# A change to a kernel

A Trainium2 kernel in raw Bass. Each change is traced through the code before it is run; then its result is given, and at the end why.

## The inputs

From the reference program:

~~~python
kernel_name = 'mk_xattn_ffn_d1_seqx_r4_ed9e60'
~~~

The reference program's inputs, by name, type and shape:

~~~text
x: float32 [2, 1024, 256]
ctx_1024: float32 [2, 154, 256]
L0_xattn_Wq: float32 [16, 256, 16]
L0_xattn_bq: float32 [16, 16]
L0_xattn_Wk: float32 [16, 256, 16]
L0_xattn_bk: float32 [16, 16]
L0_xattn_Wv: float32 [16, 256, 16]
L0_xattn_bv: float32 [16, 16]
L0_xattn_Wo: float32 [256, 256]
L0_xattn_bo: float32 [256]
L0_ffn_router_w: float32 [8, 256]
L0_ffn_w1: float32 [8, 1024, 256]
L0_ffn_w2: float32 [8, 256, 1024]
~~~

## The kernel

This version passes the check below. Parts that the changes do not touch are left out, as marked.

~~~python
import numpy as np
import concourse.bass as bass
from concourse import mybir
from contextlib import ExitStack, nullcontext
B, S, D = 2, 1024, 256
KEYS = 154
HEADS, DK = 16, 16
E, HID = 8, 1024
TOK = B * S
P = 128
TILES = TOK // P
KC = D // P
REM = KEYS - P
GH = P // DK
GROUPS = HEADS // GH
QUADS = HEADS // 4
SLOTS = (2 * TOK + E * (P - 1)) // P
ROW = D + 2
PICKS = 2 * TILES
HJ = HID // P
WB = KC * HID + HJ * D
VW = HEADS * 32 + QUADS * 64
EPS = 1e-5
# ... lines 24 to 30 stand in the diff
        def sb(name, shape, dt=fp32):
            return ctx.enter_context(nc.sbuf_tensor(name, shape, dt))
        def sem(name):
            return ctx.enter_context(nc.semaphore(name))
        id_sb = sb("id_sb", [P, P])
        mask_sb = sb("mask_sb", [P, GH])
        before_sb = sb("before_sb", [P, P])
        before_bf = sb("before_bf", [P, P], bf16)
        ones_bf = sb("ones_bf", [P, P], bf16)
        em8_sb = sb("em8_sb", [P, E])
        count_sb = sb("count_sb", [P, P])
        tilecode_sb = sb("tilecode_sb", [P, PICKS])
        lane_sb = sb("lane_sb", [P, 1])
# ... lines 44 to 55 left out
        KB = sb("KB", [P, 2 * 2 * WB], f32r)
        WS = KB[:, :].rearrange("p (e s w) -> p e s w", e=2, s=2)
# ... lines 58 to 74 left out
        wraw = big[:, 0:WB]
# ... lines 76 to 92 left out
        OT = sb("OT", [P, 2, GROUPS, P])
# ... lines 94 to 110 left out
        r_rank = sb("r_rank", [P, TILES + 1, E])
        r_i = sb("r_i", [P, E], i32)
        r_i2 = sb("r_i2", [P, E], i32)
        r_n = sb("r_n", [P, E])
        r_p = sb("r_p", [P, 2, 4 + E])
        r_st = sb("r_st", [P, E])
        r_base = sb("r_base", [P, E])
        r_pos = sb("r_pos", [P, 2, TILES])
        pos_i = sb("pos_i", [P, PICKS], i32)
# ... lines 120 to 129 stand in the diff
        tok_i = sb("tok_i", [P, SLOTS], i32)
        t_cmp = sb("t_cmp", [1, SLOTS + 1, E])
        t_e = sb("t_e", [1, SLOTS + 1])
        t_sum = sb("t_sum", [1, SLOTS])
        t_pair = sb("t_pair", [1, SLOTS], i32)
        t_val = sb("t_val", [1, SLOTS])
        t_first = sb("t_first", [1, SLOTS + 3])
        t_short = sb("t_short", [1, SLOTS + 1])
        t_tmp = sb("t_tmp", [1, SLOTS])
        t_used = sb("t_used", [1, 1], i32)
        t_split = sb("t_split", [1, SLOTS], i32)
        XG = big[:, WB:WB + 4 * ROW].rearrange("p (u c) -> p u c", u=4)
        xgT = sb("xgT", [P, 2, 2, KC, P], f32r)
        wrow = sb("wrow", [P, 4, 4])
        gtok = sb("gtok", [P, 4], i32)
        rowtok = sb("rowtok", [P, 4], i32)
# ... lines 146 to 149 left out
        ps_s = [ctx.enter_context(nc.psum_tensor(f"ps_s{u}", [P, 2, 512], fp32)) for u in range(2)]
        ps_t = [ctx.enter_context(nc.psum_tensor(f"ps_t{u}", [P, 512], fp32)) for u in range(2)]
        ps_a = ctx.enter_context(nc.psum_tensor("ps_a", [P, 512], fp32))
        ps_c = ctx.enter_context(nc.psum_tensor("ps_c", [P, 512], fp32))
        ld_k, ld_v, ld_q, ld_w, ld_c, ld_x0, ld_x1 = (sem(n) for n in
            ("ld_k", "ld_v", "ld_q", "ld_w", "ld_c", "ld_x0", "ld_x1"))
        zero_made, zero_stored, wts_made, wts_stored = (sem(n) for n in ("zero_made", "zero_stored", "wts_made", "wts_stored"))
        const_made, v_zeroed, p_zeroed = sem("const_made"), sem("v_zeroed"), sem("p_zeroed")
        bq_made = sem("bq_made")
        k_psum, k_made, kt_hi, kt_lo, kb_made, kb1_made = (sem(n) for n in
            ("k_psum", "k_made", "kt_hi", "kt_lo", "kb_made", "kb1_made"))
        kg1_made = sem("kg1_made")
        v_psum, v_made = sem("v_psum"), sem("v_made")
        st1_made, mv1_made, var1_made, rstd1_made = (sem(n) for n in ("st1_made", "mv1_made", "var1_made", "rstd1_made"))
        xn_made, xnT_psum, xnT_made = sem("xn_made"), sem("xnT_psum"), sem("xnT_made")
        q_psum, qf_made, q_hi_made, q_split = sem("q_psum"), sem("qf_made"), sem("q_hi_made"), sem("q_split")
        s_psum, mx_made, diff_made, p_made, pr_made = (sem(n) for n in ("s_psum", "mx_made", "diff_made", "p_made", "pr_made"))
        t_psum, t_made = sem("t_psum"), sem("t_made")
        half_made, fold_made, den_made, rec_made, rden_made = (sem(n) for n in
            ("half_made", "fold_made", "den_made", "rec_made", "rden_made"))
        pv_psum, rT_psum, rT_made, OT_made = (sem(n) for n in ("pv_psum", "rT_psum", "rT_made", "OT_made"))
        xb_made, wo_psum, x1_made = sem("xb_made"), sem("wo_psum"), sem("x1_made")
        vcur_made = [sem(f"vcur_made{u}") for u in range(2)]
        x1_stored = [sem(f"x1_stored{u}") for u in range(2)]
        xr_stored = [sem(f"xr_stored{u}") for u in range(2)]
# ... lines 175 to 182 stand in the diff
            ("xgT_psum", "xgT_made", "gtok_made", "wr1", "wrow_made"))
        up_psum, hid_made, hidT_psum, hidT_hi, hidT_lo, xgT_hi = (sem(n) for n in
            ("up_psum", "hid_made", "hidT_psum", "hidT_hi", "hidT_lo", "xgT_hi"))
        down_psum, ys_made, added = sem("down_psum"), sem("ys_made"), sem("added")
        dve_passed, pool_passed = sem("dve_passed"), sem("pool_passed")
        block = ctx.enter_context(nc.Block())
        LOOP0, LOOP1 = 4, TILES - 2
        def steps(eng, step):
            for t in range(LOOP0):
# ... lines 192 to 197 left out
        HALVES = 2
        WH = WB // HALVES
        FF_LOOP = 2 * TOK // P
        def ff_slots(eng, slot):
# ... lines 202 to 206 left out
            for s in range(FF_LOOP, SLOTS):
                with if_used(eng, s):
                    slot(s, s % 4, s // 4, lambda d, s=s: s + d < SLOTS)
        def block_keys(eng, b, g, made, parts=(0, 1)):
            for part in parts:
                kb = (kb_hi, kb_lo)[part]
                src = KTr[:, part, g, b * KEYS:(b + 1) * KEYS].bitcast(fp32)
                eng.tensor_tensor(kb[:, b, g, :, :], src.unsqueeze(1).to_broadcast([P, GH, KEYS]),
                                  mask_sb[:, :].unsqueeze(2).to_broadcast([P, GH, KEYS]), ALU.mult).then_inc(made, 1)
# ... lines 216 to 222 left out
        def read_used(eng):
            used[eng] = eng.value_load(t_used[0:1, 0:1], min_val=FF_LOOP, max_val=SLOTS)
        @block.sync
        def _(sp):
# ... lines 227 to 232 left out
            sp.dma_start(bv_sb[:, :], bv.unsqueeze(0).to_broadcast([P, D])).then_inc(ld_v, 16)
            sp.dma_start(before_sb[:, :], before).then_inc(ld_c, 16)
            sp.dma_start(em8_sb[:, :], em8).then_inc(ld_c, 16)
            sp.dma_start(count_sb[:, :], count).then_inc(ld_c, 16)
            sp.dma_start(tilecode_sb[:, :], tilecode).then_inc(ld_c, 16)
            sp.dma_start(lane_sb[:, :], lane).then_inc(ld_c, 16)
            sp.wait_ge(zero_made, 1)
            sp.dma_start(rows[TOK:TOK + P, :], zero[:, :]).then_inc(zero_stored, 16)
            sp.dma_start(out[TOK:TOK + P, :], zero[:, 0:D]).then_inc(zero_stored, 16)
            sp.wait_ge(v_made, B * 6)
            def step(t, u, i, has):
                if has(0):
                    if not isinstance(t, int) or t >= 2:
                        sp.wait_ge(pv_psum, t - 1)
                    src = V_all[:, t // (TILES // B), :] if isinstance(t, int) else \
                        V_all[:, bass.ds(t // (TILES // B), 1), :].squeeze(1)
                    sp.dma_start(V_cur[:, u, :], src).then_inc(vcur_made[u], 16)
# ... lines 250 to 257 left out
            for e in range(E):
                if e == 1:
                    sp.wait_ge(wts_made, 1)
                    sp.dma_start(rows[0:TOK, D:D + 2].rearrange("(t p) c -> p t c", p=P), wts[:, :, :],
                                 allow_slow_non_contiguous=True).then_inc(wts_stored, 16)
                    for u in range(2):
                        sp.wait_ge(xg_loaded[u], 16)
                if e:
                    sp.wait_ge(w_lo, HALVES * e)
                sp.dma_start(wraw, wexp[e]).then_inc(w_loaded, 16)
        @block.gpsimd
        def _(pool):
            pool.memset(ones_bf[:, :], 1.0).then_inc(const_made, 1)
            pool.memset(half_sb[:, :], -0.5).then_inc(const_made, 1)
            pool.memset(zero[:, :], 0.0).then_inc(zero_made, 1)
# ... lines 273 to 278 stand in the diff
                    pool.sem_inc(pool_passed, 1)
            def rstd(t, u, stats, made, rstd_made):
                pool.wait_ge(made, t + 1)
                pool.tensor_tensor(stats[:, u, 3:4], stats[:, u, 2:3], half_sb[:, :], ALU.pow).then_inc(rstd_made, 1)
            def xs_tile(t):
                return xs[:, bass.ds(t, 1), :].squeeze(1) if not isinstance(t, int) else xs[:, t, :]
            def split_q(t, u):
                pool.wait_ge(q_hi_made, t + 1)
                if not isinstance(t, int) or t >= 2:
                    wait_alone(s_psum, 4 * (t - 1))
                pool.tensor_tensor(q_lo[:, u, :, :], qf[:, u, :, :], q_hi[:, u, :, :].bitcast(fp32),
                                   ALU.subtract).then_inc(q_split, 1)
            def fold_quad(t, u, q):
# ... lines 292 to 294 left out
                heads = slice(4 * q, 4 * q + 4)
                if q or not isinstance(t, int) or t >= 1:
                    pool.wait_ge(fold_made, 5 * t + q)
                pool.tensor_tensor(half[:, :, :], pm[u][:, heads, 0:64], pm[u][:, heads, 64:128],
                                   ALU.add).then_inc(half_made, 1)
                pool.wait_ge(half_made, 4 * t + q + 1)
                pool.tensor_tensor(fold[:, u, heads, :], half[:, :, 0:32], half[:, :, 32:64],
                                   ALU.add).then_inc(fold_made, 1)
            def fold_rest(t, u):
                pool.wait_ge(pr_made, t + 1)
                pool.wait_ge(fold_made, 5 * t + 4)
                pool.tensor_tensor(fold[:, u, :, :], fold[:, u, :, :], pr[:, u, :, :], ALU.add).then_inc(fold_made, 1)
# ... lines 307 to 313 left out
            def step(t, u, i, has):
# ... lines 315 to 327 left out
                    fold_quad(t, u, 1)
                if has(2):
                    rstd(t + 2, u, mv1, var1_made, rstd1_made)
                if has(-1):
                    if not isinstance(t, int) or t >= 3:
                        pool.wait_ge(x1_made, t - 2)
                    pool.tensor_tensor(xb[:, v, :], xs_tile(t - 1), bo_sb[:, :], ALU.add).then_inc(xb_made, 1)
                if has(0):
                    fold_quad(t, u, 2)
# ... lines 337 to 353 stand in the diff
            pool.wait_ge(zero_stored, 32)
            for u in range(2):
                pool.wait_ge(xr_stored[u], 16 * TILES // 2)
            pool.wait_ge(wts_stored, 16)
            pool.wait_ge(gtok_made, 1)
            for u in range(4):
                gather(u)
            for u in range(2):
                pool.wait_ge(x1_stored[u], 16 * TILES // 2)
            def slot(s, u, i, has):
                if has(4):
                    wait_alone(gtok_made, s + 2)
                    wait_alone(xgT_made, s + 1)
                    wait_alone(wrow_made, s + 1)
                    gather(u)
                wait_alone(ys_made, s + 1)
                if not isinstance(s, int) or s >= 1:
                    wait_alone(added, 16 * s)
                pool.indirect_dma_start(out, bass.IndirectOffsetOnAxis(rowtok[:, u:u + 1], 0),
# ... lines 373 to 379 stand in the diff
        @block.scalar
        def _(act):
            def to_cols(v, ap):
                return act.dma_start(ap, v.rearrange("(g p) -> p g", p=P), allow_slow_non_contiguous=True)
            xv = x.rearrange("(t p) d -> p t d", p=P)
            act.dma_start(xs[:, 0:2, :], xv[:, 0:2, :]).then_inc(ld_x0, 16)
            act.dma_start(id_sb[:, :], ident).then_inc(ld_q, 16)
            act.dma_start(wq_sb[:, :, :], wq.rearrange("(c p) n -> p c n", p=P)).then_inc(ld_q, 16)
            to_cols(bq, bq_sb[:, :]).then_inc(ld_q, 16)
            act.dma_start(xs[:, 2:4, :], xv[:, 2:4, :]).then_inc(ld_x0, 16)
            act.dma_start(bo_sb[:, :], bo.unsqueeze(0).to_broadcast([P, D])).then_inc(ld_w, 16)
# ... lines 391 to 396 left out
            def evac_xnT(t, u):
# ... lines 398 to 400 left out
                act.activation(xnT[:, u, :, :], ps_a[:, 0:KC * P].rearrange("p (c n) -> p c n", c=KC),
                               ACT.Copy).then_inc(xnT_made, 1)
            def evac_q(t, u):
# ... lines 404 to 406 left out
                for g in range(GROUPS):
                    last = act.activation(qf[:, u, g, :], ps_a[:, D + g * P:D + (g + 1) * P], ACT.Identity,
                                          bias=bq4_sb[:, g:g + 1], scale=DK ** -0.5)
                last.then_inc(qf_made, 1)
# ... lines 411 to 413 left out
                act.activation(q_hi[:, u, :, :], qf[:, u, :, :], ACT.Copy).then_inc(q_hi_made, 1)
# ... lines 415 to 424 left out
            def evac_t(t, k, u):
# ... lines 426 to 428 left out
                act.activation(PT[:, k, :, :], ps_t[(5 * u + k) % 2][:, :].rearrange("p (a n) -> p a n", a=4),
                               ACT.Copy).then_inc(t_made, 1)
            def step(t, u, i, has):
# ... lines 432 to 446 left out
                if has(-2):
# ... lines 448 to 450 left out
                    act.activation(xn2T[:, :, :], ps_c[:, 0:KC * P].rearrange("p (c n) -> p c n", c=KC),
                                   ACT.Copy).then_inc(xn2T_made, 1)
                if has(0):
                    exp(t, u, 2)
                if has(-1):
# ... lines 456 to 458 left out
                    act.activation(rT[:, :, :], ps_a[:, D:2 * D].rearrange("p (g n) -> p g n", g=GROUPS),
                                   ACT.Copy).then_inc(rT_made, 1)
# ... lines 461 to 465 left out
            steps(act, step)
            act.wait_ge(r_shift, 1)
            act.activation(r_ex[:, :, :], r_a[:, :, :], ACT.Exp).then_inc(r_exp, 1)
            act.wait_ge(r_shift, 2)
            act.activation(r_e2[:, :], r_s[:, :], ACT.Exp).then_inc(r_exp, 1)
            def split_weights(e, par, n):
                act.wait_ge(w_loaded, 16 * e + 16)
                dst = WS[:, par, 0, n * WH:(n + 1) * WH] if isinstance(par, int) else \
                    WS[:, bass.ds(par, 1), 0, n * WH:(n + 1) * WH].squeeze(1)
# ... lines 475 to 492 stand in the diff
                act.wait_ge(hidT_psum, s + 1)
                if not isinstance(s, int) or s >= 1:
                    act.wait_ge(down_psum, s)
                for a in range(2):
                    act.activation(hidT[:, 0, 4 * a:4 * a + 4, :], ps_t[a][:, :].rearrange("p (a n) -> p a n", a=4),
                                   ACT.Copy).then_inc(hidT_hi, 1)
                if has(1):
                    with act.If(to_split > 0):
                        e = to_split % E
                        with act.If(to_split % (2 * E) >= E):
                            split_weights(e, e % 2, 0)
                        with act.If(to_split >= 2 * E):
                            split_weights(e, e % 2, 1)
# ... lines 506 to 509 left out
        def _(dve):
# ... lines 511 to 524 left out
            def add_eps(t, u, mv, mv_made, var_made):
                dve.wait_ge(mv_made, t + 1)
                dve.tensor_scalar(mv[:, u, 2:3], mv[:, u, 1:2], EPS, None, ALU.add).then_inc(var_made, 1)
            def norm1(t, u):
# ... lines 529 to 531 left out
                dve.tensor_scalar(xn[:, u, :], x_tile(t), mv1[:, u, 0:1], mv1[:, u, 3:4],
                                  ALU.subtract, ALU.mult).then_inc(xn_made, 1)
            def norm2(t, u, i):
# ... lines 535 to 538 left out
                dve.tensor_scalar(xn2[:, u, :], x1[:, u, :], mv2[:, u, 0:1], mv2[:, u, 3:4],
                                  ALU.subtract, ALU.mult).then_inc(xn2_made, 1)
# ... lines 541 to 548 left out
            for g in range(GROUPS):
                dve.tensor_scalar(KT[:, g, :], ps_s[0][:, g, 0:B * KEYS], bk_sb[:, g:g + 1], None,
                                  ALU.add).then_inc(k_made, 1)
# ... lines 552 to 554 left out
            dve.tensor_tensor(KTr[:, 1, :, :], KT, KTr[:, 0, :, :].bitcast(fp32), ALU.subtract).then_inc(kt_lo, 1)
# ... lines 556 to 560 left out
            for b in range(B):
# ... lines 562 to 565 left out
                for a in range(2):
                    dve.tensor_tensor(vm[:, :, a, DK * a:DK * a + DK], main[:, :, a, :], bvm[:, :, a, :],
                                      ALU.add).then_inc(v_made, 1)
                for j in range(4):
                    lanes = slice(32 * j, 32 * j + REM)
                    rest = ps_s[1][lanes, b, D:2 * D].rearrange("p (q j c) -> p q j c", j=4, c=DK)
                    bvr = bv_sb[lanes, :].rearrange("p (q j c) -> p q j c", j=4, c=DK)
                    dve.tensor_tensor(vr[lanes, :, DK * j:DK * j + DK], rest[:, :, j, :], bvr[:, :, j, :],
                                      ALU.add).then_inc(v_made, 1)
# ... lines 575 to 579 left out
            def maxima(t, q):
                dve.wait_ge(s_psum, 4 * t + q + 1)
                src, m = split_heads(q)
                dve.tensor_reduce(m, src, AX.X, ALU.max).then_inc(mx_made, 1)
            def shift(t, u, q):
# ... lines 585 to 587 left out
                src, m = split_heads(q)
                dst = diff[u][:, 4 * q:4 * q + 4, :].rearrange("p (b h) k -> p b h k", b=2)
                dve.tensor_tensor(dst, src, m.unsqueeze(3).to_broadcast([P, 2, 2, KEYS]),
                                  ALU.subtract).then_inc(diff_made, 1)
            def step(t, u, i, has):
# ... lines 593 to 597 left out
                if has(-2):
# ... lines 599 to 603 left out
                    dve.tensor_tensor(x1[:, u, :], ps_c[:, 0:D], xb[:, u, :], ALU.add).then_inc(x1_made, 1)
# ... lines 605 to 625 left out
                if has(-1):
                    dve.wait_ge(fold_made, 5 * t)
                    dve.tensor_reduce(den[:, :], fold[:, v, :, :], AX.X, ALU.add).then_inc(den_made, 1)
                if has(2):
                    add_eps(t + 2, u, mv1, mv1_made, var1_made)
                if has(-1):
# ... lines 632 to 636 left out
                    dve.tensor_copy(rden[:, :, :], rec[:, :].unsqueeze(2).to_broadcast([P, HEADS, DK]))\
# ... lines 638 to 644 left out
                if has(-1):
# ... lines 646 to 648 left out
                    dve.tensor_tensor(OT[:, v, :, :], ps_a[:, 0:D].rearrange("p (g n) -> p g n", g=GROUPS),
                                      rT[:, :, :], ALU.mult).then_inc(OT_made, 1)
                if has(-2):
                    dve.wait_ge(lg_psum, t - 1)
                    lt = LG[:, t - 2, :] if isinstance(t, int) else LG[:, bass.ds(t - 2, 1), :].squeeze(1)
                    dve.tensor_copy(lt, ps_c[:, 0:E]).then_inc(lg_made, 1)
            steps(dve, step)
            done = [0]
            def then(ins):
                done[0] += 1
                ins.then_inc(r_step, 1)
                dve.wait_ge(r_step, done[0])
            wide = [P, TILES, E]
            bc_t = lambda a: a.unsqueeze(2).to_broadcast(wide)
            bc_e = lambda a: a.unsqueeze(1).to_broadcast(wide)
            dve.wait_ge(lg_made, TILES)
            dve.wait_ge(ld_c, 80)
            then(dve.tensor_copy(before_bf[:, :], before_sb[:, :]))
            def top(src, m, o):
                then(dve.tensor_reduce(m, src, AX.X, ALU.max))
                then(dve.tensor_tensor(r_b[:, :, :], src, bc_t(m), ALU.is_ge))
                then(dve.tensor_tensor(r_b[:, :, :], r_b[:, :, :], bc_e(em8_sb[:, :]), ALU.mult))
                then(dve.tensor_reduce(r_c[:, :], r_b[:, :, :], AX.X, ALU.min))
                then(dve.tensor_tensor(o, bc_e(em8_sb[:, :]), bc_t(r_c[:, :]), ALU.is_equal))
            def first_tables():
                wide = [1, SLOTS + 1, E]
                then(dve.tensor_tensor(t_cmp[:, :, :], count_sb[0:1, 0:SLOTS + 1].unsqueeze(2).to_broadcast(wide),
                                       r_st[0:1, :].unsqueeze(1).to_broadcast(wide), ALU.is_ge))
                then(dve.tensor_reduce(t_e[:, :], t_cmp[:, :, :], AX.X, ALU.add))
                then(dve.scalar_tensor_tensor(t_sum[:, :], t_e[:, 1:SLOTS + 1], float(E), t_e[:, 0:SLOTS],
                                              ALU.mult, ALU.add))
                then(dve.tensor_scalar(t_pair[:, :], t_sum[:, :], -float(E + 1), None, ALU.add))
            top(LG[:, :, :], r_m1[:, :], r_o1[:, :, :])
            dve.tensor_tensor(r_a[:, :, :], LG[:, :, :], bc_t(r_m1[:, :]), ALU.subtract).then_inc(r_shift, 1)
            then(dve.scalar_tensor_tensor(r_rank[:, 0:TILES, :], r_o1[:, :, :], -3e38, LG[:, :, :], ALU.mult, ALU.add))
            top(r_rank[:, 0:TILES, :], r_m2[:, :], r_o2[:, :, :])
            dve.tensor_tensor(r_s[:, :], r_m2[:, :], r_m1[:, :], ALU.subtract).then_inc(r_shift, 1)
            then(dve.memset(r_pick[:, TILES, :], 0.0))
            dve.tensor_tensor(r_pick[:, 0:TILES, :], r_o1[:, :, :], r_o2[:, :, :], ALU.add).then_inc(pick_made, 1)
            dve.wait_ge(r_exp, 2)
            then(dve.tensor_reduce(r_c[:, :], r_ex[:, :, :], AX.X, ALU.add))
            then(dve.reciprocal(wts[:, :, 0], r_c[:, :]))
            dve.tensor_tensor(wts[:, :, 1], r_e2[:, :], wts[:, :, 0], ALU.mult).then_inc(wts_made, 1)
            dve.wait_ge(rank_psum, 1)
            then(dve.tensor_copy(r_rank[:, :, :], ps_a[:, 0:(TILES + 1) * E].rearrange("p (t e) -> p t e", e=E)))
            then(dve.tensor_scalar(r_i[:, :], r_rank[:, TILES, :], float(P - 1), None, ALU.add))
            then(dve.tensor_scalar(r_i2[:, :], r_i[:, :], 7, None, ALU.logical_shift_right))
            then(dve.tensor_scalar(r_n[:, :], r_i2[:, :], 1.0, None, ALU.max))
            then(dve.memset(r_p[:, :, :], 0.0))
            then(dve.tensor_copy(r_p[:, 0, 4:4 + E], r_n[:, :]))
            for n, d in enumerate((1, 2, 4)):
                then(dve.tensor_tensor(r_p[:, 1 - n % 2, 4:4 + E], r_p[:, n % 2, 4:4 + E],
                                       r_p[:, n % 2, 4 - d:4 + E - d], ALU.add))
            then(dve.tensor_tensor(r_st[:, :], r_p[:, 1, 4:4 + E], r_n[:, :], ALU.subtract))
            then(dve.tensor_scalar(r_base[:, :], r_st[:, :], float(P), None, ALU.mult))
            then(dve.tensor_tensor(r_a[:, :, :], r_rank[:, 0:TILES, :], bc_e(r_base[:, :]), ALU.add))
            for k, o in ((0, r_o1), (1, r_o2)):
                then(dve.tensor_tensor(r_b[:, :, :], r_a[:, :, :], o[:, :, :], ALU.mult))
                then(dve.tensor_reduce(r_pos[:, k, :], r_b[:, :, :], AX.X, ALU.add))
            then(dve.tensor_copy(pos_i[:, :], r_pos[:, :, :].rearrange("p k t -> p (k t)")))
            then(dve.tensor_scalar(slot_i[:, :], pos_i[:, :], 7, None, ALU.logical_shift_right))
            then(dve.tensor_scalar(slot_f[:, :], slot_i[:, :], 0.0, None, ALU.max))
# ... lines 711 to 716 stand in the diff
                picks = slice(8 * k, 8 * k + 8)
                dve.tensor_tensor(at_lane[:, picks, :], count_sb[:, :].unsqueeze(1).to_broadcast([P, 8, P]),
# ... lines 719 to 724 stand in the diff
                hi, lo = (WS[at + (k, slice(n * WH, (n + 1) * WH))] for k in range(2))
                if not isinstance(par, int):
                    hi, lo = hi.squeeze(1), lo.squeeze(1)
# ... lines 728 to 761 stand in the diff
                dve.wait_ge(xgT_psum, s + 1)
                if not isinstance(s, int) or s >= 2:
                    dve.wait_ge(up_psum, s - 1)
                turned = ps_c[:, 0:D].rearrange("p (c n) -> p c n", c=KC)
                dve.tensor_copy(xgT[:, u % 2, 0, :, :], turned).then_inc(xgT_hi, 1)
                if more:
                    dve.tensor_copy(gtok[:, u:u + 1], column(tok_i, s + 4)).then_inc(gtok_made, 1)
                dve.wait_ge(xgT_hi, s + 1)
                dve.tensor_tensor(xgT[:, u % 2, 1, :, :], turned, xgT[:, u % 2, 0, :, :].bitcast(fp32),
                                  ALU.subtract).then_inc(xgT_made, 1)
                if not isinstance(s, int) or s >= 4:
                    dve.wait_ge(added, 16 * (s - 3))
                dve.tensor_tensor(wrow[:, u, 0:2], XG[:, u, D:D + 2],
                                  t_k[:, :, s] if isinstance(s, int) else t_k[:, :, bass.ds(s, 1)].squeeze(2),
                                  ALU.mult).then_inc(wr1, 1)
                dve.tensor_copy(rowtok[:, u:u + 1], column(tok_i, s))
                dve.wait_ge(wr1, s + 1)
# ... lines 779 to 784 stand in the diff
                for a in range(2):
                    dve.wait_ge(hidT_hi, 2 * s + a + 1)
                    dve.tensor_tensor(hidT[:, 1, 4 * a:4 * a + 4, :], ps_t[a][:, :].rearrange("p (a n) -> p a n", a=4),
                                      hidT[:, 0, 4 * a:4 * a + 4, :].bitcast(fp32), ALU.subtract).then_inc(hidT_lo, 1)
                if has(2):
                    take_rows(s + 2, (u + 2) % 4, has(6))
                if has(1):
                    with dve.If(to_split > 0):
                        e = to_split % E
                        with dve.If(to_split % (2 * E) >= E):
                            split_weights(e, e % 2, 0)
                        with dve.If(to_split >= 2 * E):
                            split_weights(e, e % 2, 1)
                dve.wait_ge(down_psum, s + 1)
                dve.wait_ge(wrow_made, s + 1)
                if not isinstance(s, int) or s >= 2:
# ... lines 801 to 807 stand in the diff
        @block.tensor
        def _(pe):
            mm = pe.matmul
            def keep_busy(n):
                for _ in range(n):
                    mm(ps_t[0][:, :].rearrange("p (a n) -> p a n", a=4), ones_bf[:, :],
                       ones_bf[:, :].unsqueeze(1).to_broadcast([P, 4, P]), start=True, stop=True)
            pe.wait_ge(const_made, 2)
            keep_busy(12)
            pe.wait_ge(ld_k, 64)
            for g in range(GROUPS):
                for c in range(KC):
                    last = mm(ps_s[0][:, g, 0:B * KEYS], wk_sb[:, c, g * P:(g + 1) * P], ctx_sb[:, c, :],
                              start=c == 0, stop=c == KC - 1)
            last.then_inc(k_psum, 1)
            def xn_transposes(t, u):
# ... lines 824 to 826 left out
                for c in range(KC):
                    last = pe.transpose(ps_a[:, c * P:(c + 1) * P], xn[:, u, c * P:(c + 1) * P], id_sb[:, :])
                last.then_inc(xnT_psum, 1)
            def q_product(t, u):
                pe.wait_ge(xnT_made, t + 1)
                for g in range(GROUPS):
                    for c in range(KC):
                        last = mm(ps_a[:, D + g * P:D + (g + 1) * P], wq_sb[:, c, g * P:(g + 1) * P],
                                  xnT[:, u, c, :], start=c == 0, stop=c == KC - 1)
                last.then_inc(q_psum, 1)
# ... lines 837 to 839 left out
            for b in range(B):
                for c in range(KC):
                    mm(ps_s[1][:, b, 0:D], ctx_sb[:, c, b * KEYS:b * KEYS + P], wv_sb[:, c, :],
                       start=c == 0, stop=c == KC - 1)
                for c in range(KC):
                    for j in range(4):
                        last = mm(ps_s[1][32 * j:32 * j + REM, b, D:2 * D],
                                  ctx_sb[:, c, b * KEYS + P:(b + 1) * KEYS], wv_sb[:, c, :],
                                  start=c == 0, stop=c == KC - 1)
            last.then_inc(v_psum, 1)
            q_product(0, 0)
            def scores(t, u, q):
# ... lines 852 to 859 left out
                for j in range(2):
                    for k, (a, kb) in enumerate(((q_hi, kb_hi), (q_hi, kb_lo), (q_lo, kb_hi))):
# ... lines 862 to 865 left out
                        last = mm(ps_s[q % 2][:, j, 0:2 * KEYS].rearrange("p (h k) -> p h k", h=2),
                                  a[:, u, g, :], rhs, start=k == 0, stop=k == 2)
                last.then_inc(s_psum, 1)
            def p_transposes(t, k, u):
# ... lines 870 to 875 left out
                for j in range(4):
                    src = pm[u][:, 4 * k + j, :] if k < 4 else \
                        pr[:, u, 4 * j:4 * j + 4, :].rearrange("p h k -> p (h k)")
                    last = pe.transpose(ps_t[(5 * u + k) % 2][:, j * P:(j + 1) * P], src, id_sb[:, :])
                last.then_inc(t_psum, 1)
            def pv(t, u, i):
# ... lines 882 to 885 left out
                for g in range(GROUPS):
                    cols = slice(g * P, (g + 1) * P)
                    for a in range(2):
                        qd = 2 * g + a
                        mm(ps_a[64 * a:64 * a + 64, cols], V_cur[:, u, HEADS * 32 + 64 * qd:HEADS * 32 + 64 * qd + 64],
                           PT[:, 4, qd, :], start=True, stop=True, skip_group_check=True)
                    for a in range(2):
                        for r in range(4):
                            h = g * GH + 2 * r + a
                            last = mm(ps_a[32 * r:32 * r + 32, cols], V_cur[:, u, 32 * h:32 * h + 32],
                                      PT[:, h // 4, h % 4, :], start=False, stop=True, skip_group_check=True)
                last.then_inc(pv_psum, 1)
            def rec_transposes(t):
                pe.wait_ge(rden_made, t + 1)
                for g in range(GROUPS):
                    last = pe.transpose(ps_a[:, D + g * P:D + (g + 1) * P],
                                        rden[:, g * GH:(g + 1) * GH, :].rearrange("p h c -> p (h c)"), id_sb[:, :])
                last.then_inc(rT_psum, 1)
            def wo_product(t, u):
# ... lines 905 to 907 left out
                for g in range(GROUPS):
                    last = mm(ps_c[:, 0:D], OT[:, u, g, :], wo_sb[:, g, :], start=g == 0, stop=g == GROUPS - 1)
                last.then_inc(wo_psum, 1)
            def xn2_transposes(t, u):
                pe.wait_ge(xn2_made, t + 1)
                for c in range(KC):
                    last = pe.transpose(ps_c[:, c * P:(c + 1) * P], xn2[:, u, c * P:(c + 1) * P], id_sb[:, :])
                last.then_inc(xn2T_psum, 1)
            def router(t, u):
                pe.wait_ge(xn2T_made, t + 1)
                for c in range(KC):
                    last = mm(ps_c[:, 0:E], xn2T[:, c, :], rw_sb[:, c, :], start=c == 0, stop=c == KC - 1)
                last.then_inc(lg_psum, 1)
# ... lines 921 to 958 left out
            pe.wait_ge(v_made, B * 6)
            pe.wait_ge(ld_w, 48)
            steps(pe, step)
            pe.wait_ge(pick_made, 1)
            pe.wait_ge(const_made, 2)
            cols = ps_a[:, 0:(TILES + 1) * E].rearrange("p (t e) -> p t e", e=E)
            mm(cols, before_bf[:, :], r_pick[:, :, :], start=True, stop=True)
            for t in range(TILES):
                last = mm(cols[:, t + 1:TILES + 1, :], ones_bf[:, :],
# ... lines 968 to 979 stand in the diff
                pe.wait_ge(xg_loaded[u], 16 * count)
                if not isinstance(s, int) or s >= 1:
                    pe.wait_ge(xgT_made, s)
                for c in range(KC):
                    last = pe.transpose(ps_c[:, c * P:(c + 1) * P], XG[:, u, c * P:(c + 1) * P], id_sb[:, :])
                last.then_inc(xgT_psum, 1)
            w1 = WS[:, :, :, 0:KC * HID].rearrange("p e s (c h) -> p e s c h", c=KC)
            w2 = WS[:, :, :, KC * HID:WB].rearrange("p e s (j d) -> p e s j d", j=HJ)
# ... lines 988 to 995 stand in the diff
                for c in range(2):
                    for k in range(KC):
                        for n, (a, w) in enumerate(PARTS):
                            last = mm(ps_s[0][:, c, :], xgT[:, u % 2, a, k, :],
                                      w1[:, bass.ds(par, 1), w, k, 512 * c:512 * (c + 1)].squeeze(1),
                                      start=k == 0 and n == 0, stop=k == KC - 1 and n == 2)
# ... lines 1002 to 1007 stand in the diff
                for j in range(HJ):
                    for n, (a, w) in enumerate(PARTS):
                        last = mm(ps_s[1][:, u % 2, 0:D], hidT[:, a, j, :],
                                  w2[:, bass.ds(par, 1), w, j, :].squeeze(1),
# ... lines 1012 to 1021 stand in the diff
                pair = pe.value_load(table(t_pair, s), min_val=0, max_val=E * E - 1)
                e0, e1 = pair % E, pair // E
                pe.wait_ge(hid_made, s + 1)
                for j in range(HJ):
                    last = pe.transpose(ps_t[j // 4][:, (j % 4) * P:(j % 4 + 1) * P], hid[:, j * P:(j + 1) * P],
                                        id_sb[:, :])
                last.then_inc(hidT_psum, 1)
                if has(2):
                    row_transposes(s + 2, (u + 2) % 4)
                if has(1):
# ... lines 1032 to 1035 left out
def kernel(x, ctx_1024, L0_xattn_Wq, L0_xattn_bq, L0_xattn_Wk, L0_xattn_bk, L0_xattn_Wv, L0_xattn_bv,
# ... lines 1037 to 1044 left out
    data = {
        "x": laid(x).reshape(TOK, D),
# ... lines 1047 to 1060 left out
        "em8": np.broadcast_to(np.arange(E) - float(E), (P, E)).astype(np.float32),
        "count": np.broadcast_to(np.arange(P), (P, P)).astype(np.float32),
        "tilecode": np.broadcast_to(np.arange(TILES)[None] - TILES * np.array([[1], [3]]), (P, 2, TILES))
                      .reshape(P, PICKS).astype(np.float32),
# ... lines 1065 to 1071 left out
    args.append(nc.dram_tensor("result", [TOK + P, D], mybir.dt.float32, kind="ExternalOutput").ap())
    xattn_moe_kernel(nc, *args)
    r = _run(nc, [arrays], core_ids=[0])
    return r.results[0]["result"][0:TOK].reshape(B, S, D)
~~~

## The check

Each version is built for the chip and then run in the instruction-level simulator with its race detector on. The run must end, and the outputs must be finite and agree with the reference within bounds. A version can fail by a data race, a semaphore race, a deadlock, NaN or inf, wrong values, a read of memory that it has not written, or a refusal by the build. The simulator fills memory that was never written with NaN and refuses most reads of bytes that still belong to an earlier tile.

## Change 1, to the kernel above

~~~diff
--- before.py
+++ after.py
@@ -24,7 +24,7 @@
 def xattn_moe_kernel(nc, x, ctxT, wq, bq, wk, bk, wv, bv, wo, bo, rwT, wexp,
                      ident, headmask, before, em8, count, tilecode, lane, out):
     fp32, f32r = mybir.dt.float32, mybir.dt.float32r
-    bf16, i32 = mybir.dt.bfloat16, mybir.dt.int32
+    bf16, fp16, i32 = mybir.dt.bfloat16, mybir.dt.float16, mybir.dt.int32
     ALU, ACT, AX = mybir.AluOpType, mybir.ActivationFunctionType, mybir.AxisListType
     rows = nc.dram_tensor("rows", [TOK + P, ROW], fp32).ap()
     with ExitStack() as ctx:
@@ -120,10 +120,11 @@
         slot_i = sb("slot_i", [P, PICKS], i32)
         slot_f = sb("slot_f", [P, PICKS])
         lane_f = sb("lane_f", [P, PICKS])
-        at_lane = sb("at_lane", [P, PICKS, P], bf16)
-        at_slot = sb("at_slot", [P, PICKS, SLOTS], bf16)
-        coded = sb("coded", [P, PICKS, 2, SLOTS], bf16)
-        codes = sb("codes", [P, 2, SLOTS])
+        at_lane = sb("at_lane", [P, PICKS, P], fp16)
+        at_slot = sb("at_slot", [P, PICKS, SLOTS], fp16)
+        coded = sb("coded", [P, PICKS, SLOTS], fp16)
+        lane_1 = sb("lane_1", [P, 2])
+        pick_code = sb("pick_code", [P, PICKS], fp16)
         t_k = sb("t_k", [P, 2, SLOTS])
         t_a = sb("t_a", [P, SLOTS])
         t_b = sb("t_b", [P, SLOTS])
@@ -175,8 +176,9 @@
         st2_made, mv2_made, var2_made, rstd2_made, xn2_made = (sem(n) for n in ("st2_made", "mv2_made", "var2_made", "rstd2_made", "xn2_made"))
         xn2T_psum, xn2T_made, lg_psum, lg_made = (sem(n) for n in ("xn2T_psum", "xn2T_made", "lg_psum", "lg_made"))
         r_step, r_shift, r_exp, pick_made, rank_psum = (sem(n) for n in ("r_step", "r_shift", "r_exp", "pick_made", "rank_psum"))
-        at_slot_made, at_lane_made, coded_made, codes_psum, toks_made, tables_made = (sem(n) for n in
-            ("at_slot_made", "at_lane_made", "coded_made", "codes_psum", "toks_made", "tables_made"))
+        at_slot_made, at_lane_made, coded_made, codes_psum, tables_made = (sem(n) for n in
+            ("at_slot_made", "at_lane_made", "coded_made", "codes_psum", "tables_made"))
+        lane_made, code_made, pairs_made = sem("lane_made"), sem("code_made"), sem("pairs_made")
         w_loaded, w_hi, w_lo = sem("w_loaded"), sem("w_hi"), sem("w_lo")
         xg_loaded = [sem(f"xg_loaded{u}") for u in range(4)]
         xgT_psum, xgT_made, gtok_made, wr1, wrow_made = (sem(n) for n in
@@ -273,6 +275,14 @@
             pool.memset(V_all[:, :, :], 0.0).then_inc(v_zeroed, 1)
             pool.memset(pr[:, :, :, :], 0.0).then_inc(p_zeroed, 1)
             pool.wait_ge(const_made, 2)
+            pool.wait_ge(ld_c, 80)
+            pool.tensor_scalar(lane_1[:, 0:1], lane_sb[:, :], float(TOK + 1), None, ALU.add).then_inc(lane_made, 1)
+            pool.tensor_scalar(lane_1[:, 1:2], lane_sb[:, :], -1.0, -float(3 * TOK + 1), ALU.mult, ALU.add).then_inc(lane_made, 1)
+            pool.wait_ge(lane_made, 2)
+            for k in range(2):
+                picks = slice(k * TILES, (k + 1) * TILES)
+                pool.tensor_scalar(pick_code[:, picks], tilecode_sb[:, picks], float(P) * (1 - 2 * k),
+                                   lane_1[:, k:k + 1], ALU.mult, ALU.add).then_inc(code_made, 1)
             def wait_alone(s, n):
                 pool.wait_ge(s, n)
                 if not isinstance(n, int):
@@ -337,17 +347,6 @@
             pool.wait_ge(ld_w, 48)
             pool.wait_ge(ld_x1, 16)
             steps(pool, step)
-            def split_first(n):
-                pool.wait_ge(w_hi, n + 1)
-                cols = slice(n * WH, (n + 1) * WH)
-                pool.tensor_tensor(WS[:, 0, 1, cols], wraw[:, cols], WS[:, 0, 0, cols].bitcast(fp32),
-                                   ALU.subtract).then_inc(w_lo, 1)
-            split_first(0)
-            pool.wait_ge(at_slot_made, 1)
-            pool.tensor_tensor(coded[:, :, 1, :], at_slot[:, :, :],
-                               tilecode_sb[:, :].unsqueeze(2).to_broadcast([P, PICKS, SLOTS]),
-                               ALU.mult).then_inc(coded_made, 1)
-            split_first(1)
             def gather(u):
                 pool.indirect_dma_start(XG[:, u, :], None, rows,
                                         bass.IndirectOffsetOnAxis(gtok[:, u:u + 1], 0)).then_inc(xg_loaded[u], 16)
@@ -373,7 +372,7 @@
                                         ys[:, u % 2, :], None, compute_op=ALU.add).then_inc(added, 16)
                 if isinstance(s, int) and s >= FF_LOOP:
                     pool.wait_ge(added, 16 * (s + 1))
-            pool.wait_ge(tables_made, 1)
+            pool.wait_ge(pairs_made, 1)
             read_used(pool)
             ff_slots(pool, slot)
             pool.wait_ge(added, 16 * FF_LOOP)
@@ -475,18 +474,18 @@
                 act.activation(dst, wraw[:, n * WH:(n + 1) * WH], ACT.Copy).then_inc(w_hi, 1)
             for n in range(HALVES):
                 split_weights(0, 0, n)
-            act.wait_ge(at_slot_made, 1)
-            act.activation(coded[:, :, 0, :], at_slot[:, :, :], ACT.Copy, scale=lane_sb[:, 0:1]).then_inc(coded_made, 1)
             def gelu(s):
                 act.wait_ge(up_psum, s + 1)
                 if not isinstance(s, int) or s >= 1:
                     act.wait_ge(hidT_psum, s)
                 act.activation(hid.rearrange("p (c n) -> p c n", c=2), ps_s[0][:, :, :],
                                ACT.Gelu).then_inc(hid_made, 1)
+            act.wait_ge(wts_made, 1)
             act.activation(r_e2[:, 0:1], lane_sb[:, :], ACT.Gelu)
-            act.wait_ge(tables_made, 1)
+            act.wait_ge(pairs_made, 1)
             read_used(act)
             gelu(0)
+            act.wait_ge(tables_made, 1)
             def slot(s, u, i, has):
                 if has(1):
                     to_split = act.value_load(table(t_split, s), min_val=0, max_val=4 * E - 1)
@@ -711,6 +710,11 @@
             dve.tensor_tensor(at_slot[:, :, :], count_sb[:, 0:SLOTS].unsqueeze(1).to_broadcast([P, PICKS, SLOTS]),
                               slot_f[:, :].unsqueeze(2).to_broadcast([P, PICKS, SLOTS]),
                               ALU.is_equal).then_inc(at_slot_made, 1)
+            dve.wait_ge(code_made, 2)
+            dve.wait_ge(at_slot_made, 1)
+            dve.tensor_tensor(coded[:, :, :], at_slot[:, :, :],
+                              pick_code[:, :].unsqueeze(2).to_broadcast([P, PICKS, SLOTS]),
+                              ALU.mult).then_inc(coded_made, 1)
             then(dve.scalar_tensor_tensor(lane_f[:, :], slot_f[:, :], -float(P),
                                           r_pos[:, :, :].rearrange("p k t -> p (k t)"), ALU.mult, ALU.add))
             for k in range(4):
@@ -719,6 +723,7 @@
                                   lane_f[:, picks].unsqueeze(2).to_broadcast([P, 8, P]),
                                   ALU.is_equal).then_inc(at_lane_made, 1)
             first_tables()
+            dve.tensor_copy(t_used[:, :], r_p[0:1, 1, 3 + E:4 + E]).then_inc(pairs_made, 1)
             def split_weights(e, par, n):
                 dve.wait_ge(w_hi, HALVES * e + n + 1)
                 at = (slice(None), par) if isinstance(par, int) else (slice(None), bass.ds(par, 1))
@@ -728,34 +733,34 @@
                 dve.tensor_tensor(lo, wraw[:, n * WH:(n + 1) * WH], hi.bitcast(fp32),
                                   ALU.subtract).then_inc(w_lo, 1)
             dve.wait_ge(codes_psum, 1)
-            then(dve.tensor_copy(codes[:, :, :], ps_c[:, 0:2 * SLOTS].rearrange("p (v s) -> p v s", v=2)))
-            src, code = codes[:, 0, :], codes[:, 1, :]
-            then(dve.tensor_scalar(t_k[:, 1, :], code, -1.5 * TILES, None, ALU.is_lt))
-            then(dve.tensor_scalar(t_k[:, 0, :], t_k[:, 1, :], -1.0, 1.0, ALU.mult, ALU.add))
-            then(dve.scalar_tensor_tensor(t_a[:, :], code, float(P), src, ALU.mult, ALU.add))
-            then(dve.scalar_tensor_tensor(t_a[:, :], t_k[:, 1, :], float(2 * TILES * P), t_a[:, :], ALU.mult, ALU.add))
-            then(dve.tensor_scalar(t_b[:, :], code, -0.5, None, ALU.is_ge))
-            then(dve.tensor_scalar(t_b[:, :], t_b[:, :], lane_sb[:, 0:1], float(TOK), ALU.mult, ALU.add))
-            dve.tensor_tensor(tok_i[:, :], t_a[:, :], t_b[:, :], ALU.add).then_inc(toks_made, 1)
-            dve.wait_ge(toks_made, 1)
-            dve.tensor_copy(gtok[:, :], tok_i[:, 0:4]).then_inc(gtok_made, 1)
-            then(dve.tensor_copy(t_used[:, :], r_p[0:1, 1, 3 + E:4 + E]))
-            then(dve.scalar_tensor_tensor(t_val[:, :], t_e[:, 0:SLOTS], float(E) - 0.5, t_e[:, 0:SLOTS],
-                                          ALU.is_lt, ALU.mult))
-            then(dve.memset(t_first[:, :], 0.0))
-            then(dve.memset(t_first[:, 1:2], 1.0))
-            then(dve.tensor_tensor(t_first[:, 2:SLOTS + 1], t_e[:, 1:SLOTS], t_e[:, 0:SLOTS - 1], ALU.subtract))
-            then(dve.tensor_tensor(t_short[:, :], t_first[:, 1:SLOTS + 2], t_first[:, 2:SLOTS + 3], ALU.max))
-            then(dve.tensor_tensor(t_short[:, :], t_short[:, :], t_first[:, 0:SLOTS + 1], ALU.mult))
-            then(dve.tensor_tensor(t_tmp[:, :], t_short[:, 1:SLOTS + 1], t_short[:, 0:SLOTS], ALU.subtract))
-            then(dve.tensor_tensor(t_tmp[:, :], t_tmp[:, :], t_first[:, 0:SLOTS], ALU.add))
-            then(dve.scalar_tensor_tensor(t_sum[:, :], t_tmp[:, :], 2.0, t_first[:, 1:SLOTS + 1], ALU.mult, ALU.add))
-            then(dve.tensor_scalar(t_short[:, 0:SLOTS], t_e[:, 0:SLOTS], float(E) - 0.5, None, ALU.is_lt))
-            then(dve.tensor_tensor(t_sum[:, :], t_sum[:, :], t_short[:, 0:SLOTS], ALU.mult))
-            then(dve.tensor_tensor(t_tmp[:, :], t_tmp[:, :], t_first[:, 1:SLOTS + 1], ALU.max))
-            then(dve.tensor_tensor(t_tmp[:, :], t_tmp[:, :], t_val[:, :], ALU.mult))
-            dve.scalar_tensor_tensor(t_split[:, :], t_sum[:, :], float(E), t_tmp[:, :],
-                                     ALU.mult, ALU.add).then_inc(tables_made, 1)
+            code = ps_a[:, 0:SLOTS]
+            then(dve.tensor_scalar(t_a[:, :], code, -1.0, None, ALU.mult))
+            then(dve.tensor_tensor(t_a[:, :], code, t_a[:, :], ALU.max))
+            then(dve.tensor_scalar(t_b[:, :], code, 0.0, lane_1[:, 0:1], ALU.is_equal, ALU.mult))
+            dve.scalar_tensor_tensor(gtok[:, :], t_a[:, 0:4], -1.0, t_b[:, 0:4], ALU.add, ALU.add).then_inc(gtok_made, 1)
+            then(dve.scalar_tensor_tensor(tok_i[:, :], t_a[:, :], -1.0, t_b[:, :], ALU.add, ALU.add))
+            then(dve.tensor_scalar(t_k[:, 0, :], code, 0.0, None, ALU.is_gt))
+            then(dve.tensor_scalar(t_k[:, 1, :], code, 0.0, None, ALU.is_lt))
+            split_weights(0, 0, 0)
+            def split_tables_1():
+                then(dve.scalar_tensor_tensor(t_val[:, :], t_e[:, 0:SLOTS], float(E) - 0.5, t_e[:, 0:SLOTS],
+                                              ALU.is_lt, ALU.mult))
+                then(dve.memset(t_first[:, :], 0.0))
+                then(dve.memset(t_first[:, 1:2], 1.0))
+                then(dve.tensor_tensor(t_first[:, 2:SLOTS + 1], t_e[:, 1:SLOTS], t_e[:, 0:SLOTS - 1], ALU.subtract))
+                then(dve.tensor_tensor(t_short[:, :], t_first[:, 1:SLOTS + 2], t_first[:, 2:SLOTS + 3], ALU.max))
+                then(dve.tensor_tensor(t_short[:, :], t_short[:, :], t_first[:, 0:SLOTS + 1], ALU.mult))
+            def split_tables_2():
+                then(dve.tensor_tensor(t_tmp[:, :], t_short[:, 1:SLOTS + 1], t_short[:, 0:SLOTS], ALU.subtract))
+                then(dve.tensor_tensor(t_tmp[:, :], t_tmp[:, :], t_first[:, 0:SLOTS], ALU.add))
+                then(dve.scalar_tensor_tensor(t_sum[:, :], t_tmp[:, :], 2.0, t_first[:, 1:SLOTS + 1], ALU.mult, ALU.add))
+                then(dve.tensor_scalar(t_short[:, 0:SLOTS], t_e[:, 0:SLOTS], float(E) - 0.5, None, ALU.is_lt))
+                then(dve.tensor_tensor(t_sum[:, :], t_sum[:, :], t_short[:, 0:SLOTS], ALU.mult))
+                then(dve.tensor_tensor(t_tmp[:, :], t_tmp[:, :], t_first[:, 1:SLOTS + 1], ALU.max))
+                then(dve.tensor_tensor(t_tmp[:, :], t_tmp[:, :], t_val[:, :], ALU.mult))
+                dve.scalar_tensor_tensor(t_split[:, :], t_sum[:, :], float(E), t_tmp[:, :],
+                                         ALU.mult, ALU.add).then_inc(tables_made, 1)
+            split_tables_1()
             def column(a, s):
                 return a[:, s:s + 1] if isinstance(s, int) else a[:, bass.ds(s, 1)]
             def take_rows(s, u, more):
@@ -779,6 +784,8 @@
                 dve.tensor_tensor(wrow[:, u, 3:4], wrow[:, u, 0:1], wrow[:, u, 1:2], ALU.add).then_inc(wrow_made, 1)
             take_rows(0, 0, True)
             take_rows(1, 1, True)
+            split_tables_2()
+            split_weights(0, 0, 1)
             def slot(s, u, i, has):
                 if has(1):
                     to_split = dve.value_load(table(t_split, s), min_val=0, max_val=4 * E - 1)
@@ -801,7 +808,7 @@
                     dve.wait_ge(added, 16 * (s - 1))
                 dve.tensor_scalar(ys[:, u % 2, :], ps_s[1][:, u % 2, 0:D], wrow[:, u, 3:4], None,
                                   ALU.mult).then_inc(ys_made, 1)
-            dve.wait_ge(tables_made, 1)
+            dve.wait_ge(pairs_made, 1)
             dve.wait_ge(tables_made, 1)
             read_used(dve)
             ff_slots(dve, slot)
@@ -968,12 +975,11 @@
                           r_pick[:, t:t + 1, :].to_broadcast([P, TILES - t, E]),
                           start=False, stop=True, skip_group_check=True)
             last.then_inc(rank_psum, 1)
-            pe.wait_ge(coded_made, 2)
+            pe.wait_ge(coded_made, 1)
             for n in range(PICKS):
                 if n % 8 == 0:
                     pe.wait_ge(at_lane_made, n // 8 + 1)
-                last = mm(ps_c[:, 0:2 * SLOTS], at_lane[:, n, :], coded[:, n, :, :].rearrange("p v s -> p (v s)"),
-                          start=n == 0, stop=n == PICKS - 1)
+                last = mm(ps_a[:, 0:SLOTS], at_lane[:, n, :], coded[:, n, :], start=n == 0, stop=n == PICKS - 1)
             last.then_inc(codes_psum, 1)
             def row_transposes(s, u):
                 count = s // 4 + 1
@@ -988,8 +994,7 @@
             PARTS = ((0, 0), (0, 1), (1, 0))
             def up(s, u, e):
                 par = e % 2
-                pe.wait_ge(w_hi, HALVES * e + HALVES)
-                pe.wait_ge(w_lo, HALVES * e + HALVES)
+                pe.wait_ge(w_lo, HALVES * e + 1)
                 pe.wait_ge(xgT_made, s + 1)
                 if not isinstance(s, int) or s >= 1:
                     pe.wait_ge(hid_made, s)
@@ -1002,6 +1007,7 @@
                 last.then_inc(up_psum, 1)
             def down(s, u, e):
                 par = e % 2
+                pe.wait_ge(w_lo, HALVES * e + HALVES)
                 pe.wait_ge(hidT_lo, 2 * s + 2)
                 if not isinstance(s, int) or s >= 2:
                     pe.wait_ge(ys_made, s - 1)
@@ -1012,10 +1018,9 @@
                                   start=j == 0 and n == 0, stop=j == HJ - 1 and n == 2)
                 last.then_inc(down_psum, 1)
             keep_busy(20)
-            pe.wait_ge(toks_made, 1)
             row_transposes(0, 0)
             row_transposes(1, 1)
-            pe.wait_ge(tables_made, 1)
+            pe.wait_ge(pairs_made, 1)
             read_used(pe)
             up(0, 0, 0)
             def slot(s, u, i, has):
~~~

### Trace

1. The hunks in order:
 - `fp16` is named.
 - `at_lane`, `at_slot` and `coded` become fp16. `coded` loses its middle axis and `codes` goes. `lane_1` [P,2] and `pick_code` [P,32] fp16 are new.
 - `toks_made` goes; `lane_made`, `code_made` and `pairs_made` come.
 - Pool computes `lane_1` and `pick_code` early and loses `split_first` and its part of `coded`. It waits `pairs_made` before `read_used`.
 - ACT loses its part of `coded`, waits `wts_made` before the Gelu warm-up, `pairs_made` before `gelu(0)`, and `tables_made` after it.
 - DVE makes `coded`, copies `t_used` early, decodes from `ps_a`, does both first weight splits and cuts the split tables in two.
 - PE puts the codes into `ps_a[:, 0:39]`. `up` waits only `w_lo >= 2e+1`, and `down` waits `w_lo >= 2e+2`.

2. Constants: TOK=2048, TILES=16, PICKS=32, SLOTS=5112//128=39, FF_LOOP=32, WB=2048+2048=4096, WH=2048.

3. Is the new code arithmetic right? `tilecode` is t-16 for k=0 and t-48 for k=1. For k=0: 128(t-16)+lane+2049 = tok+1. For k=1: -128(t-48)-lane-6145 = -(tok+1). The range is 1 to 2048 in magnitude. fp16 has 11 significant bits, so every integer to 2048 is exact, the last one (t=15, lane 127) included. Each (lane, slot) gets at most one pick, so the fp32 sum is exact. The old formulas, `code*P+src` and an empty row at lane+TOK, agree with lane being the partition index, although the `lane` data line is left out.

4. Decoding: `t_a` = max(code, -code). For a filled place `t_b`=0 and the index is tok+1-1 = tok. For an empty one code is 0 (or -0, still equal), `t_b`=lane+2049, and the index is 2048+lane, at most 2175 in `rows` of TOK+P=2176. `t_k` is code>0 for the first pick and code<0 for the second. Empty places now get 0 for both, multiplied by the zeroed weights stored in `rows`, so they stay 0.

5. Who makes `pick_code` first? Pool waits `ld_c` 80, which is five DMAs of 16 (before, em8, count, tilecode, lane), issued by sync before its wait on `zero_made`. Pool has already issued the zero memset, so there is no cycle. The `lane_1` columns increment `lane_made` twice and Pool waits 2 before reading them. `code_made` reaches 2 and DVE waits 2; that also covers DVE's later read of `lane_1`. Both operands sit in SBUF, as GpSimd needs.

6. `coded` on DVE: could it read `at_slot` stale? The Trainium skill's VectorE page warns that DRAIN does not make a same-engine read-after-write safe. `dve.wait_ge(at_slot_made, 1)` stands between them. PE waits `coded_made` 1, the single increment now made, and `at_lane_made` 1 to 4.

7. `ps_a` reuse: rank sums sit in columns 0:136 and are read by DVE's `then(dve.tensor_copy(r_rank...))`. `coded` is issued after that wait, so `coded_made` orders the first code matmul behind the read. n=0 has `start=True`, which clears the bank's bits under the PSUM page's first_mm rule; n=1..31 accumulate. DVE reads after `codes_psum`. No later printed matmul targets `ps_a`.

8. `ps_c`: `pe.wait_ge(toks_made, 1)` is gone. Can transposes overwrite something unread? The codes are no longer there. Its last reader is the `LG` copy, counted by `lg_made`, and `pick_made` comes from DVE after `lg_made` 16. `row_transposes(0,0)` also waits `xg_loaded[0]` 16, hence `gtok_made`. Closed.

9. Operands of the decode: `code` is the sole PSUM tensor input of each instruction, including the `max` with `t_a` in SBUF. `lane_1[:, 0:1]` is a pointer scalar beside an immediate. The outputs are fp32 or int32 in SBUF. `gtok` reads `t_a` and `t_b` after their `then` waits; `tok_i` and both parts of `t_k` are waited before `take_rows`. `coded[:, n, :]` is [128,39] against `at_lane[:, n, :]` [128,128], both fp16.

10. First splits: ACT raises `w_hi` to 1 and 2. DVE's `split_weights(0,0,0)` waits 1 and raises `w_lo` to 1; `(0,0,1)` waits 2 and raises it to 2. The function is defined before its first call. Formerly Pool raised these; now DVE alone raises `w_lo`. The region also held attention keys, but `codes_psum` puts this DVE write after PE's attention work. Sync reloads `wraw` for e=1 only at `w_lo` 2, which follows both ACT and DVE reads.

11. Is `up` safe with one half? `w1` is columns 0:2048, exactly half 0; `w2` is 2048:4096, half 1. For e=3, `up` needs 7, and the seventh increment is half 0 of e=3: DVE waited `w_hi` 7 for it, so the hi half is ordered too. `down` needs 8. For e=7 the values are 15 and 16. In a slot that splits both halves, half 0 is called first. The missing `w_hi` wait is implied through `w_lo`.

12. Could the prologue deadlock? DVE issues `gtok_made` 1 before anything needing gathered rows. Pool needs `wts_stored`, which sync issues after `wts_made`, independent of `w_lo`. Gathers raise `xg_loaded`, PE transposes slot 0, and `take_rows(0)` raises `xgT_made` 1. PE then transposes slot 1, and `take_rows(1)` follows. PE needs `pairs_made`, raised long before, then `w_lo` 1. ACT's `gelu(0)` needs `up_psum` 1, and its following `tables_made` needs DVE's `take_rows(1)` and `split_tables_2`, whose PE transposes come before `up` on PE. No cycle.

13. `t_used` and `t_pair`: `first_tables` waits after every write through `then`, then the copy of `t_used` raises `pairs_made`. Hence PE, Pool and ACT read finished data. `r_p[...,1,...]` is the final prefix-sum row (1,0,1). ACT reads `t_split` only after its moved `tables_made` wait; DVE has both waits before `read_used`. PE's printed slot loads `t_pair` only.

14. Does the ACT warm-up overwrite `r_e2` while DVE reads it? `wts_made` is the increment of that very read. It also follows DVE's `ld_c` 80, so `lane_sb` is loaded. Closed.

15. `split_tables_2` after `take_rows`: each chained step still uses `then`, and `t_short` is complete from part 1. `gtok_made` goes 1, 2, 3 as before; Pool's slot 0 waits 2. The `gtok` overwrite in `take_rows(0)` follows `xgT_psum`, hence the finished gather.

16. Space shrinks: `coded` loses 2496 bytes and `codes` 312, while `lane_1` and `pick_code` add 72. Semaphores grow by two net; the printed names stay far below 256.

17. Forecast: nothing found fails on the printed lines. The riskiest new access is PE reading `w1` in `up` with half of the former waits; it is closed by DVE's `dve.wait_ge(w_hi, HALVES * e + n + 1)` ahead of the `w_lo` increment. The tightest value is code 2048 in fp16, which is exact. The version is expected to pass.

Verdict before the run: it passes the check (chance of passing: 88 in 100).

### Result

The version passed the check.

## Why change 1 passed

A near version failed with a data race:

~~~text
PsumBankConflict: PSUM bank conflict (core 0): PE WRITE(ps_c) and the earlier DVE READ(ps_c) both use PSUM bank 7, partitions 0-31, and nothing orders them: the earlier instruction is DVE instruction #427 and engine PE is only synchronized with DVE instructions through #424.
Prior Instruction I-2828 : DVE TensorScalarPtr wait:S[r_step]>=44 out=[dt.float32@t_k_set+39:[[78, 128], [1, 39]]] in=[dt.float32@ps_c_set:[[512, 128], [1, 39]], 0] op0=AluOpType.is_lt reverse0=False op1=AluOpType.bypass reverse1=False apply_transpose=False is_tensor_scalar_addr=False is_scalar_tensor_tensor=False is_tensor_tensor_scan=False negate_second_output=False  update:S[r_step]++1
[cut]
~~~

From that version to this one:

~~~diff
--- before.py
+++ after.py
@@ -734,5 +734,5 @@
                                   ALU.subtract).then_inc(w_lo, 1)
             dve.wait_ge(codes_psum, 1)
-            code = ps_c[:, 0:SLOTS]
+            code = ps_a[:, 0:SLOTS]
             then(dve.tensor_scalar(t_a[:, :], code, -1.0, None, ALU.mult))
             then(dve.tensor_tensor(t_a[:, :], code, t_a[:, :], ALU.max))
@@ -980,5 +980,5 @@
                 if n % 8 == 0:
                     pe.wait_ge(at_lane_made, n // 8 + 1)
-                last = mm(ps_c[:, 0:SLOTS], at_lane[:, n, :], coded[:, n, :], start=n == 0, stop=n == PICKS - 1)
+                last = mm(ps_a[:, 0:SLOTS], at_lane[:, n, :], coded[:, n, :], start=n == 0, stop=n == PICKS - 1)
             last.then_inc(codes_psum, 1)
             def row_transposes(s, u):
~~~

The easiest place to break was the decode on DVE. `gtok` is written and `gtok_made` raised while three instructions of the decode are still to come: `tok_i` (through `t_a` and `t_b` only, so not PSUM), then the `is_gt` and `is_lt` lines for `t_k`, which read PSUM. `gtok_made` releases Pool's gather, then `xg_loaded[0]`, then PE's `row_transposes(0, 0)`, which writes `ps_c`. The removed `pe.wait_ge(toks_made, 1)` no longer stands there. In the old kernel DVE had also copied the codes to SBUF before that semaphore rose.

The near version kept the codes in `ps_c`. Its message names DVE #427, the `is_lt` read of `ps_c`, with PE ordered only through #424. #424 is likely the `gtok` write, and the PE write is likely the first row transpose, as its id is cut.

Here `code = ps_a[:, 0:SLOTS]` and the matching `mm(ps_a[:, 0:SLOTS], ...)` put the late reads in another bank, which no later printed PE line writes. The earlier rank sums in `ps_a` are read before `coded` is issued, and PE waits `coded_made`. The deciding rule, from the PSUM page and the message, is that two engines' accesses to one bank and quadrant need an order. No run shows the chip's behaviour.

The trace in hindsight. Steps 7 and 8 decided it: the rank sums are read before the codes overwrite `ps_a`, and the codes no longer share `ps_c` with the transposes. Step 8 did not spell out that `is_gt` and `is_lt` still read `code` after `gtok_made`; the `is_lt` read is the one that the near version's message names. Recounted: 39 slots, 136 rank columns, codes to 2048, row index at most 2175, `w_lo` 7 and 8 for e=3, 2496, 312 and 72 bytes, two net semaphores. Step 3's lane value and step 10's attention keys rest partly on left-out lines. The pass settles those doubts for the simulator.

To carry over. When a PE wait is removed and an earlier semaphore starts the chain to its next PSUM write, list every read of that bank issued after the increment, and check that each has an order against that write, or move it to a bank the chain does not write.
